# A change to a kernel

A Trainium2 kernel in raw Bass. Each change is traced through the code before it is run; then its result is given, and at the end why.

## The inputs

The reference program's inputs, by name, type and shape:

~~~text
x: float32 [32, 100, 256]
ctx_1024: float32 [32, 361, 256]
L0_xattn_Wq: float32 [256, 256]
L0_xattn_bq: float32 [256]
L0_xattn_Wk: float32 [256, 256]
L0_xattn_bk: float32 [256]
L0_xattn_Wv: float32 [256, 256]
L0_xattn_bv: float32 [256]
L0_xattn_gamma: float32 [256]
L0_xattn_beta: float32 [256]
L0_ffn_ln_g: float32 [256]
L0_ffn_ln_b: float32 [256]
L0_ffn_rW: float32 [256, 8]
L0_ffn_rb: float32 [8]
L0_ffn_W1: float32 [8, 256, 512]
L0_ffn_b1: float32 [8, 512]
L0_ffn_W2: float32 [8, 512, 256]
L0_ffn_b2: float32 [8, 256]
~~~

## The kernel

This version passes the check below. Parts that the changes do not touch are left out, as marked.

~~~python
import concourse.bass as bass
from concourse import mybir
from contextlib import ExitStack
FP32 = mybir.dt.float32
BF16 = mybir.dt.bfloat16
I32 = mybir.dt.int32
U32 = mybir.dt.uint32
ALU = mybir.AluOpType
ACT = mybir.ActivationFunctionType
AXIS = mybir.AxisListType
B, Q, D = 32, 100, 256
KEYS = 361
H, DH = 16, 16
E, HF = 8, 512
EPS = 1e-5
KT = 3
KPAD = KT * 128
LAST = KEYS - 2 * 128
PROD = [0, 0, 0, 1, 1, 2]
QPART = [0, 1, 2, 0, 1, 0]
ROWS = 16 * len(PROD)
MROW = 125
G = 4
NG = G * KT
TINY = 1e-30
FIRST = 4
X_LOADS = [slice(0, FIRST), slice(FIRST, 12), slice(12, 22), slice(22, B)]
X_PER = {-1: 0, 0: 10, 1: 10}
TAIL_FROM = B - 2
X_PARTS = [slice(0, FIRST), slice(FIRST, 12), slice(12, B)]
SCORES_LAG, GUARD_LAG, VALUES_LAG = 3, 6, 9
QPAD = 128
# ... lines 33 to 36 left out
GROUPS = [slice(0, EARLY), slice(EARLY, B)]
class Batch:
    def __init__(self, turn, c):
        self.index = turn * 3 + c if c or isinstance(turn, int) else turn * 3
        self.slot = c % 3
        self.turn = turn + c // 3 if c // 3 else turn
        self.known = isinstance(turn, int)
    def valid(self):
        return not self.known or 0 <= self.index < B
class Tile:
    def __init__(self, turn, c):
        self.known = isinstance(turn, int)
        self.base, self.c = turn, c
        self.index = turn * 4 + c if c or self.known else turn * 4
        self.slot = c % 2
        self.ring = c % 4
        self.pair = turn * 2 + c // 2 if c // 2 or self.known else turn * 2
        self.turn = turn + c // 4 if c // 4 else turn
    def later(self, n):
        return Tile(self.base, self.c + n)
def after(eng, sem, value):
    if isinstance(value, int) and value <= 0:
        return
    eng.wait_ge(sem, value)
def lagging(turn, i, s, lag):
# ... lines 62 to 73 stand in the diff
    def at(user, index):
        offset, place = users[user]
        if n.known and offset < 0 and index >= TAIL_FROM:
            place = TAIL["PE"].get(user, place)
        return (index - offset) * NG + place, list(users).index(user)
    here = n.index if n.known else 0
    others = [(at(user, m), user, m) for user in users for m in range(here - 6, here + 7) if not n.known or 0 <= m < B]
    before = [o for o in others if o[0] < at(name, here)]
    if not before:
        return None, 0
# ... lines 84 to 93 left out
def build(nc, x, ctx_t, wq_t, bq, wk_t, bk, wv_t, bv, gamma, beta, ln_g, ln_b, rw, rb, w1, b1, w2, b2,
          ident_d, route_c, sum_c, zscr, zf_d, odd_d, out):
    es = ExitStack()
    with es:
        def sem(name):
            return es.enter_context(nc.semaphore(name))
        def sb(stack, name, shape, dt=FP32):
            return stack.enter_context(nc.sbuf_tensor(name, shape, dt))
        def pb(stack, name, shape, dt=FP32):
            return stack.enter_context(nc.psum_tensor(name, shape, dt))
        x_all = sb(es, "x_all", [Q, B, D])
        logits = sb(es, "logits", [Q, B, E])
        rw_s = sb(es, "rw_s", [128, 2, E])
        rw_in = sb(es, "rw_in", [128, 2, E])
        lng_c = sb(es, "lng_c", [128, 2])
        lnb_c = sb(es, "lnb_c", [128, 2])
        b1_s = sb(es, "b1_s", [128, E, 4])
        route_const, rw_scaled, shift_done, rb_shifted, b1_loaded, b1_shift, b1_shifted = (sem(k) for k in (
            "route_const", "rw_scaled", "shift_done", "rb_shifted", "b1_loaded", "b1_shift", "b1_shifted"))
        rb_s = sb(es, "rb_s", [Q, E])
        w1_s = sb(es, "w1_s", [128, 2, E, HF])
        ident = sb(es, "ident", [128, 128])
        mean0 = sb(es, "mean0", [Q, B])
# ... lines 117 to 123 stand in the diff
        rows_written = sem("rows_written")
        memsets, pad_written = sem("memsets"), sem("pad_written")
        ln0_step = sem("ln0_step")
        stats0_done = sem("stats0_done")
        x2_stored = sem("x2_stored")
        wt = sb(es, "wt", [Q, 2, B])
        ct = sb(es, "ct", [128, 3, 2, KPAD])
        k_part = sb(es, "k_part", [128, 3, 3, 2, KPAD], BF16)
        k_rest = sb(es, "k_rest", [128, 2, KEYS])
        k_stack = sb(es, "k_stack", [128, 3, H, KPAD], BF16)
        v_raw = sb(es, "v_raw", [128, KT * H, DH])
        p_t = sb(es, "p_t", [128, 2, KT, 4 * Q])
        w2_s = k_stack[:].rearrange("p s h k -> p (s h k)")[:, 0:2 * E * 4 * D].bitcast(FP32).rearrange("p (e c f) -> p e c f", e=E, c=4)
# ... lines 137 to 144 left out
        cst, sums = carve(k_rest[0:Q].rearrange("q t k -> q (t k)"), (E + B + 128 + 1, 2 * Q))
# ... lines 146 to 168 left out
        def over_e(t):
            return t.unsqueeze(2).broadcast_to([Q, t.shape[1], E])
# ... lines 171 to 174 left out
        def route_exponentials(act, group):
            part = GROUPS[group]
            act.wait_ge(exp_asked, group + 1)
            nc.scalar.activation(pr[:, part], big1[:, part], ACT.Exp).then_inc(exp_ready, 1)
# ... lines 179 to 184 left out
        def choose(dve, group, c):
            v, part = nc.vector, GROUPS[group]
            revb = rev.unsqueeze(1).broadcast_to([Q, part.stop - part.start, E])
# ... lines 188 to 233 left out
        att = ExitStack()
        with att:
            stats0 = sb(att, "stats0", [Q, B, 6])
            ln0 = [sb(att, f"ln0_{k}", [Q, B]) for k in range(3)]
            wq_s = sb(att, "wq_s", [128, 2, D])
            wk_s = sb(att, "wk_s", [128, 2, D])
            wv_s = sb(att, "wv_s", [128, 2, D])
            bq_s = sb(att, "bq_s", [128, 2])
            bk_s = sb(att, "bk_s", [128, 2])
            bv_s = sb(att, "bv_s", [128, D])
            row_c = [sb(att, f"row_c{k}", [Q, D]) for k in range(2)]
            drow = sb(att, "drow", [Q, D])
# ... lines 246 to 252 stand in the diff
            negmax = sb(att, "negmax", [Q, 3, H])
            m_rows = sb(att, "m_rows", [Q, 3 * H], BF16)
            m_rest = sb(att, "m_rest", [Q, H])
            m_part = sb(att, "m_part", [3 * H, Q], BF16)
            ident_bf = sb(att, "ident_bf", [Q, Q], BF16)
            zt_s = sb(att, "zt_s", [128, G * Q])
            den = sb(att, "den", [Q, H])
            rden = sb(att, "rden", [Q, H])
            zn = sb(att, "zn", [Q, H, DH])
# ... lines 262 to 277 left out
            warm = sb(att, "warm", [1, 1])
            half = sb(att, "half", [Q, 2])
# ... lines 280 to 289 left out
            q_stacked = [sem(f"q_stacked{k}") for k in range(3)]
# ... lines 291 to 297 left out
            k_rest_ready, k_low_ready, q_low_ready = sem("k_rest_ready"), sem("k_low_ready"), sem("q_low_ready")
# ... lines 299 to 308 left out
            rstd0_ready, nb0_ready, td_ready, xbeta_ready = sem("rstd0_ready"), sem("nb0_ready"), sem("td_ready"), sem("xbeta_ready")
            zft_done, zft_copied, logits_done, logits_ready = sem("zft_done"), sem("zft_copied"), sem("logits_done"), sem("logits_ready")
            M_STEPS = 4
            m_high, m_mid, m_low = (m_rows[:, H * k:H * k + H] for k in range(3))
# ... lines 313 to 315 left out
                h += n
            STACK_LOADS = 16 * len(PROD)
            Z_STEPS = 3
            blk = att.enter_context(nc.Block())
            @blk.sync
            def _(sp):
                sp.dma_start(wk_s[:], wk_t).then_inc(k_const, 16)
                sp.wait_ge(pad_written, 1)
                sp.dma_start(ct[:, 0, :, 0:KEYS], ctx_t[0]).then_inc(ctx_loaded[0], 16)
                sp.dma_start(bk_s[:], bk).then_inc(k_const, 16)
# ... lines 326 to 342 stand in the diff
                    if isinstance(turn, int) and i == -1:
                        later_loads()
                    for s in range(NG):
                        early = moment(turn, i, s)
                        for n in due(turn, i, s, 4, "SP", "ctx"):
                            if n.known and n.index < 3:
                                continue
                            sp.wait_ge(v2_done, n.index - 2)
                            sp.wait_ge(v01_done, n.index - 2)
                            sp.dma_start(ct[:, n.slot, :, 0:KEYS], ctx_t[n.index]).then_inc(ctx_loaded[n.slot], 16)
                        for d in due(turn, i, s, -1, "SP", "zin"):
                            sp.wait_ge(z_stored[d.slot], 16 * d.turn + 16)
                            rows = zscr[d.slot].rearrange("h q w -> (h q w)").rearrange("(r n) -> r n", n=D)
                            sp.dma_start(z_in[:, d.slot], rows).then_inc(z_loaded[d.slot], 16)
                        for m in due(turn, i, s, 1, "SP", "max"):
                            sp.wait_ge(m_copied, m.index + 1)
                            sp.dma_start(q_stack[MROW:MROW + 3, m.slot, :, 0:Q], m_part[:]).then_inc(m_stacked[m.slot], 16)
                        for d in due(turn, i, s, -1, "SP", "zout"):
# ... lines 361 to 366 stand in the diff
                                sp.dma_start(q_stack[g:ROWS:len(PROD), w.slot].rearrange("r h k -> r (h k)"),
                                             q_part[:, w.slot, p].rearrange("p t k -> p (t k)")).then_inc(q_stacked[w.slot], 16)
                        for w in due(turn, i, s, 3, "SP", "k"):
                            sp.wait_ge(k_low_ready, w.index + 1)
                            after(sp, s_t_done, NG * w.index - NG * 2)
                            for g, p in enumerate(PROD):
                                sp.dma_start(k_stack[g:ROWS:len(PROD), w.slot].rearrange("r h k -> r (h k)"),
                                             k_part[:, w.slot, p].rearrange("p t k -> p (t k)")).then_inc(k_stacked[w.slot], 16)
                        for f in due(turn, i, s, -3, "SP", "zf"):
                            sp.wait_ge(zf_ready, f.index + 1)
                            sp.dma_start(zf_d[f.index, :, 0:D], zf_s[:, f.slot]).then_inc(zf_stored[f.slot], 16)
                            sp.wait_ge(x2_step, f.index + 1)
                            sp.dma_start(out[f.index], x_all[:, f.index]).then_inc(x2_stored, 16)
                        if early("store"):
                            store_gates(sp, 0)
                    if isinstance(turn, int) and i == 30:
                        sp.wait_ge(k_low_ready, B)
                        sp.dma_start(cst, route_c).then_inc(cst_loaded, 16)
                        sp.dma_start(sums, sum_c).then_inc(cst_loaded, 16)
                pipeline(sp, iteration, last=9)
                for k in range(3):
# ... lines 388 to 396 stand in the diff
                g = nc.gpsimd
                def inverse_deviation_x(k):
                    pool.wait_ge(ln0_step, 8 * (k + 1))
                    g.tensor_tensor(rstd0[:, X_PARTS[k]], ln0[0][:, X_PARTS[k]], half[:, 0:1].broadcast_to([Q, X_PARTS[k].stop - X_PARTS[k].start]), ALU.pow).then_inc(rstd0_ready, 1)
                inverse_deviation_x(0)
                def iteration(turn, i):
                    if isinstance(turn, int) and i == 2:
                        for k in range(4):
                            pool.wait_ge(x_loaded[k], 16)
                        pool.wait_ge(tail_const, 16 * 2)
                    for s in range(NG):
                        for b in due(turn, i, s, 1, "POOL", "m_low"):
                            pool.wait_ge(m_split, M_STEPS * b.index + 3)
                            g.tensor_tensor(m_low, m_rest[:], m_mid, ALU.subtract).then_inc(m_split, 1)
                        for e in due(turn, i, s, -2, "POOL", "xb"):
                            after(pool, y_step, 2 * e.index)
                            g.tensor_tensor(xb[:], x_all[:, e.index, :], row_c[1][:], ALU.add).then_inc(xbeta_ready, 1)
                        for b in due(turn, i, s, 1, "POOL", "m_rest"):
                            pool.wait_ge(m_split, M_STEPS * b.index + 1)
                            g.tensor_tensor(m_rest[:], negmax[:, b.slot], m_high, ALU.subtract).then_inc(m_split, 1)
                        for a in due(turn, i, s, 3, "POOL", "q_low"):
                            pool.wait_ge(qm_ready, a.index + 1)
                            g.tensor_tensor(q_part[:, a.slot, 2, :, 0:Q], q_rest[:], q_part[:, a.slot, 1, :, 0:Q], ALU.subtract).then_inc(q_low_ready, 1)
                        for e in due(turn, i, s, -2, "POOL", "y"):
# ... lines 421 to 425 left out
                        for e in due(turn, i, s, -2, "POOL", "rstd2"):
                            pool.wait_ge(var2_ready, 3 * e.index + 3)
                            g.tensor_tensor(rstd2[:], var2[:], half[:], ALU.pow).then_inc(rstd2_ready, 1)
                            pool.wait_ge(rstd2_ready, e.index + 1)
                            g.tensor_tensor(nb2[:], nmean[:].broadcast_to([Q, 2]), rstd2[:], ALU.mult).then_inc(nb2_ready, 1)
                            g.tensor_tensor(gain[:], rstd2[:, 0:1], unit[:], ALU.add).then_inc(gain_ready, 1)
                        for a in due(turn, i, s, 3, "POOL", "k_rest"):
                            pool.wait_ge(kh_ready, 2 * a.index + 2)
                            pool.wait_ge(k_full_ready, 2 * a.index + 2)
                            g.tensor_tensor(k_rest[:], k_rest[:], k_part[:, a.slot, 0, :, 0:KEYS], ALU.subtract).then_inc(k_rest_ready, 1)
                        for a in due(turn, i, s, 3, "POOL", "k_low"):
                            pool.wait_ge(km_ready, a.index + 1)
                            g.tensor_tensor(k_part[:, a.slot, 2, :, 0:KEYS], k_rest[:], k_part[:, a.slot, 1, :, 0:KEYS], ALU.subtract).then_inc(k_low_ready, 1)
                        for a in due(turn, i, s, 3, "POOL", "q_rest"):
                            pool.wait_ge(qh_ready, 2 * a.index + 2)
                            pool.wait_ge(q_full_ready, 2 * a.index + 2)
                            g.tensor_tensor(q_rest[:], q_rest[:], q_part[:, a.slot, 0, :, 0:Q], ALU.subtract).then_inc(q_rest_ready, 1)
                        for e in due(turn, i, s, -2, "POOL", "u"):
                            pool.wait_ge(td_ready, e.index + 1)
                            after(pool, y_step, 2 * e.index)
                            pool.wait_ge(z_loaded[e.slot], 16 * e.turn + 16)
                            g.tensor_tensor(u[:], z_in[:, e.slot, :], td[:], ALU.add).then_inc(u_ready, 1)
                        for e in due(turn, i, s, -2, "POOL", "rstd"):
                            pool.wait_ge(var_ready, 2 * e.index + 2)
# ... lines 450 to 457 stand in the diff
                pj_high = {"k0": (3, PLACE["PE"]["k0"]), "k1": (3, PLACE["PE"]["k1"]), "v0": (1, PLACE["PE"]["v0"]), "v1": (1, PLACE["PE"]["v1"])}
                pj_low = {"v2": (1, PLACE["PE"]["v2"]), "dt": (3, PLACE["PE"]["dt"]), "q": (3, PLACE["PE"]["q"])}
                tr_users = {"router": (-3, PLACE["PE"]["router"]), "z": (-1, PLACE["PE"]["z"]), "zft": (-3, PLACE["PE"]["zft"]), "max": (1, PLACE["PE"]["max"])}
                def wait_bank_free(users, name, n):
                    other, index = occupant_before(users, name, n)
                    if other in ("v0", "v1"):
                        pe.wait_ge(v01_biased, index + 1)
                    elif other == "v2":
                        pe.wait_ge(v2_biased, index + 1)
                    elif other == "k0":
                        pe.wait_ge(k_full_ready, 2 * index + 1)
                    elif other == "k1":
# ... lines 470 to 482 left out
                def project_keys(a, t):
                    if t == 0:
                        if a.known and a.index == 0:
# ... lines 486 to 492 left out
                def transpose_rows(a):
                    if a.known and a.index == 0:
# ... lines 495 to 497 left out
                    for c in range(2):
                        last = nc.tensor.transpose(pj[0][:, c * Q:c * Q + Q], drow[:, c * 128:c * 128 + 128], ident[0:Q, 0:Q])
# ... lines 500 to 508 left out
                def project_values(b, kt):
                    if b.known and b.index == 0:
# ... lines 511 to 513 left out
                    if kt == 2:
                        wait_bank_free(pj_low, "v2", b)
                    bank = pj[1 - kt // 2]
                    for c in range(2):
                        last = nc.tensor.matmul(bank[:, kt % 2 * D:kt % 2 * D + D], ct[:, b.slot, c, kt * 128:kt * 128 + 128],
                                                wv_s[:, c, :], start=(c == 0), stop=(c == 1))
                    if kt > 0:
                        last.then_inc((v01_done, v2_done)[kt - 1], 1)
                def score_rows(b, h):
                    if h == 0:
# ... lines 524 to 532 stand in the diff
                def max_transposed(b):
                    pe.wait_ge(m_split, M_STEPS * (b.index + 1))
                    if b.known and b.index == 0:
                        pe.wait_ge(ident_ready, 1)
                    wait_bank_free(tr_users, "max", b)
                    nc.tensor.matmul(tr[0:3 * H, 0:Q], m_rows[:], ident_bf[:], start=True, stop=True).then_inc(mt_done, 1)
                def scores(b, g):
                    if g == 0:
                        pe.wait_ge(m_stacked[b.slot], 16 * b.turn + 16)
                    after(pe, exp_done, NG * b.index + g - 1)
                    kt = g % KT
                    for j in range(4):
                        h = 4 * (g // KT) + j
                        last = nc.tensor.matmul(s_t[g % 2][:, j * Q:j * Q + Q], k_stack[:, b.slot, h, kt * 128:kt * 128 + 128],
                                                q_stack[:, b.slot, h, 0:Q], start=True, stop=True)
                    last.then_inc(s_t_done, 1)
                def values(b, quad):
# ... lines 550 to 553 left out
                    for kt in range(KT):
                        n = LAST if kt == KT - 1 else 128
                        for j in range(4):
                            last = nc.tensor.matmul(zt[32 * j:32 * j + 32, quad * Q:quad * Q + Q], v_aug[0:n, b.slot, kt * H + 4 * quad + j, :],
# ... lines 558 to 571 left out
                def router(f):
                    if f.known and f.index == 0:
# ... lines 574 to 580 left out
                def iteration(turn, i):
                    for s in range(NG):
                        early = moment(turn, i, s)
                        n, g = lagging(turn, i, s, VALUES_LAG)
                        if n.valid() and g % KT == 0:
                            values(n, g // KT)
                        for t in range(2):
                            for a in due(turn, i, s, 3, "PE", f"k{t}"):
                                project_keys(a, t)
                        n, g = lagging(turn, i, s, SCORES_LAG)
                        if n.valid():
                            scores(n, g)
                        for kt in range(3):
                            for b in due(turn, i, s, 1, "PE", f"v{kt}"):
                                project_values(b, kt)
                        for a in due(turn, i, s, 3, "PE", "dt"):
                            transpose_rows(a)
                        for f in due(turn, i, s, -3, "PE", "router"):
                            router(f)
                        b = Batch(turn, i + 1)
                        for h in ROW_SLOTS[s] if b.valid() else ():
                            score_rows(b, h)
                        for d in due(turn, i, s, -1, "PE", "z"):
                            z_rows(d)
                        for f in due(turn, i, s, -3, "PE", "zft"):
                            zf_transposed(f)
                        for a in due(turn, i, s, 3, "PE", "q"):
                            project_queries(a)
                        for b in due(turn, i, s, 1, "PE", "max"):
                            if b.known and b.index == 0:
                                pe.wait_ge(rb_shifted, 1)
                            max_transposed(b)
                        if isinstance(turn, int) and (i, s) == (-2, 6):
                            pe.wait_ge(route_const, 64)
                            for c in range(2):
                                last = nc.tensor.matmul(tr[0:Q, 0:E], lnb_c[:, c:c + 1].broadcast_to([128, Q]), rw_in[:, c], start=(c == 0), stop=(c == 1))
# ... lines 617 to 622 left out
            def _(act):
# ... lines 624 to 627 left out
                def queries_high(a):
                    act.wait_ge(q_done, a.index + 1)
                    after(act, q_stacked[a.slot], STACK_LOADS * a.turn)
                    for t in range(2):
                        nc.scalar.activation(q_part[:, a.slot, 0, t, 0:Q], pj[0][:, t * Q:t * Q + Q], ACT.Identity,
                                             bias=bq_s[:, t:t + 1]).then_inc(qh_ready, 1)
                    after(act, q_low_ready, a.index)
# ... lines 635 to 637 left out
                def keys_high(a, t):
# ... lines 639 to 645 left out
                    nc.scalar.activation(k_rest[:, t], pj[1][:, 0:KEYS], ACT.Identity,
                                         bias=bk_s[:, t:t + 1]).then_inc(k_full_ready, 1)
                def queries_middle(a):
                    act.wait_ge(q_rest_ready, a.index + 1)
                    nc.scalar.activation(q_part[:, a.slot, 1, :, 0:Q], q_rest[:], ACT.Copy).then_inc(qm_ready, 1)
                def keys_middle(a):
                    act.wait_ge(k_rest_ready, a.index + 1)
                    nc.scalar.activation(k_part[:, a.slot, 1, :, 0:KEYS], k_rest[:], ACT.Copy).then_inc(km_ready, 1)
                def normalised(b, dst, ready):
                    nc.scalar.activation(dst[:], x_all[:, b.index, :], ACT.Identity, bias=nb0[:, bass.ds(b.index, 1)],
# ... lines 656 to 660 left out
                def normalise_y(b):
# ... lines 662 to 665 left out
                    nc.scalar.activation(zf_s[:, b.slot], y[:], ACT.Identity, bias=nb2[:, 1:2], scale=rstd2[:, 1:2]).then_inc(zf_ready, 1)
                    nc.scalar.activation(x_all[:, b.index, :], y[:], ACT.Identity, bias=nb2[:, 0:1], scale=gain[:]).then_inc(x2_step, 1)
                def exponentials(b, g):
                    quad, kt = g // KT, g % KT
                    act.wait_ge(s_t_done, NG * b.index + g + 1)
                    if kt == 0:
                        after(act, pv_done, G * b.index + quad - 1)
                    nc.scalar.activation(p_t[:, quad % 2, kt, :], s_t[g % 2][:, 0:4 * Q], ACT.Exp).then_inc(exp_done, 1)
                xv = x.rearrange("b q d -> q b d")
                act.dma_start(x_all[:, X_LOADS[0], :], xv[:, X_LOADS[0], :]).then_inc(x_loaded[0], 16)
# ... lines 676 to 695 stand in the diff
                    if isinstance(turn, int) and 31 <= i < 34:
                        last = i - 2
                        act.wait_ge(s_t_done, NG * (last + 1))
                        for e in range(E)[3 * (last % 3):3 * (last % 3) + 3]:
                            act.dma_start(w2_s[:, e], w2[e].rearrange("(c p) f -> p c f", p=128)).then_inc(w2_loaded, 16)
                    if isinstance(turn, int) and i == 34:
                        act.wait_ge(pv_done, G * B)
                        act.dma_start(b2_s, b2.unsqueeze(0).broadcast_to([128, E, D])).then_inc(w2_loaded, 16)
                    if isinstance(turn, int) and i == -1:
                        for k in (2, 3):
                            act.dma_start(x_all[:, X_LOADS[k], :], xv[:, X_LOADS[k], :]).then_inc(x_loaded[k], 16)
                    for s in range(NG):
# ... lines 708 to 711 left out
                        if n.valid():
                            exponentials(n, g)
                        for a in due(turn, i, s, 3, "ACT", "drow"):
                            if a.known and a.index == 0:
                                act.wait_ge(nb0_ready, 1)
                            after(act, dt_done, a.index)
                            normalised(a, drow, d_ready)
# ... lines 719 to 731 left out
                        for b in due(turn, i, s, 1, "ACT", "max"):
                            act.wait_ge(mt_done, b.index + 1)
                            p = Batch(b.turn, b.slot - 1) if not b.known else Batch(0, b.index - 1)
                            if p.valid():
                                act.wait_ge(m_stacked[p.slot], 16 * p.turn + 16)
                            nc.scalar.activation(m_part[:], tr[0:3 * H, 0:Q], ACT.Copy).then_inc(m_copied, 1)
# ... lines 738 to 740 left out
                        for b in due(turn, i, s, 1, "ACT", "m_high"):
                            act.wait_ge(max_done, H * b.index + H)
                            after(act, mt_done, b.index)
                            nc.scalar.activation(m_high, negmax[:, b.slot], ACT.Copy).then_inc(m_split, 1)
                        for a in due(turn, i, s, 3, "ACT", "k_mid"):
                            keys_middle(a)
                        for d in due(turn, i, s, -1, "ACT", "zt"):
                            act.wait_ge(pv_done, G * d.index + G)
                            after(act, zrow_done, d.index)
                            nc.scalar.activation(zt_s[:], zt[:, 0:G * Q], ACT.Copy).then_inc(zt_copied, 1)
                        for e in due(turn, i, s, -2, "ACT", "u"):
# ... lines 752 to 757 stand in the diff
            @blk.vector
            def _(dve):
                v = nc.vector
# ... lines 761 to 766 stand in the diff
                    ins.then_inc(ln0_step, 1)
                    dve.wait_ge(ln0_step, count[0])
                def x_sums(batches):
                    for b in batches:
                        v.bn_stats(stats0[:, b, :], x_all[:, b, :]).then_inc(stats0_done, 1)
                def x_variance(k):
                    part = X_PARTS[k]
                    dve.wait_ge(stats0_done, part.stop)
                    me, mo = stats0[:, part, 1], stats0[:, part, 4]
# ... lines 776 to 784 left out
                def x_offset(k):
                    part = X_PARTS[k]
                    dve.wait_ge(rstd0_ready, k + 1)
                    v.scalar_tensor_tensor(nb0[:, part], mean0[:, part], -1.0, rstd0[:, part], ALU.mult, ALU.mult).then_inc(nb0_ready, 1)
                dve.wait_ge(x_loaded[0], 16)
                x_sums(range(B)[X_LOADS[0]])
                def values_biased(b, last):
                    after(dve, v_ready, b.index)
                    if last:
                        dve.wait_ge(v2_done, b.index + 1)
                        v.tensor_tensor(v_raw[:, 2 * H:3 * H, :].rearrange("p h d -> p (h d)"), pj[0][:, 0:D],
                                        bv_s[:, :], ALU.add).then_inc(v2_biased, 1)
                    else:
                        dve.wait_ge(v01_done, b.index + 1)
                        bias2 = bv_s[:, :].unsqueeze(1).broadcast_to([128, 2, D])
                        v.tensor_tensor(v_raw[:, 0:2 * H, :].rearrange("p (t h) d -> p t (h d)", t=2), pj[1][:, :].rearrange("p (t n) -> p t n", t=2),
# ... lines 801 to 809 left out
                def row_max(b, h):
                    dve.wait_ge(s_row_done, H * b.index + h + 1)
# ... lines 812 to 814 left out
                def guard(b, quad):
                    dve.wait_ge(exp_done, NG * b.index + KT * quad + KT)
# ... lines 817 to 824 left out
                def z_normalised(b):
                    dve.wait_ge(z_step, Z_STEPS * b.index + 2)
                    p = Batch(b.turn, b.slot - 1) if not b.known else Batch(0, b.index - 1)
                    if p.valid():
                        dve.wait_ge(z_stored[p.slot], 16 * p.turn + 16)
                    v.tensor_tensor(zn[:], heads[:, :, 0:DH], rden[:].unsqueeze(2).broadcast_to([Q, H, DH]),
# ... lines 831 to 848 left out
                def add_logits(b):
                    dve.wait_ge(logits_done, b.index + 1)
                    v.tensor_tensor(logits[:, b.index, :], tr[0:Q, 256:256 + E], rb_s[:], ALU.add).then_inc(logits_ready, 1)
# ... lines 852 to 861 left out
                def early_lanes(m):
                    c, half_part = m // 2, slice(m % 2 * EARLY // 2, (m % 2 + 1) * EARLY // 2)
# ... lines 864 to 866 left out
                    v.tensor_tensor(lane_early[:, c, half_part], lanes.unsqueeze(1).broadcast_to([Q, EARLY // 2, 128]),
                                    lane[:, c, half_part].unsqueeze(2).broadcast_to([Q, EARLY // 2, 128]), ALU.is_equal).then_inc(lanes_early, 1)
                def iteration(turn, i):
                    for s in range(NG):
                        early = moment(turn, i, s)
                        firsts, seconds = (due(turn, i, s, -2, "DVE", name) for name in ("var", "var2"))
                        for e in firsts:
                            dve.wait_ge(stats_done, 2 * e.index + 1)
                        for e in seconds:
                            dve.wait_ge(stats_done, 2 * e.index + 2)
                        n, g = lagging(turn, i, s, GUARD_LAG)
                        if n.valid() and g % KT == 0:
                            guard(n, g // KT)
                        for b in due(turn, i, s, 1, "DVE", "v"):
                            values_cleaned(b)
# ... lines 882 to 887 stand in the diff
                                if b0 == X_LOADS[k].start:
                                    dve.wait_ge(x_loaded[k], 16)
                            x_sums(range(b0, b0 + 1))
                        if isinstance(turn, int) and (i, s) == (-1, 0):
                            dve.wait_ge(route_const, 64)
                            for c in range(2):
                                v.tensor_scalar(rw_s[:, c], rw_in[:, c], lng_c[:, c:c + 1], None, ALU.mult).then_inc(rw_scaled, 1)
                            dve.wait_ge(shift_done, 1)
                            v.tensor_tensor(rb_s[:], rb_s[:], tr[0:Q, 0:E], ALU.add).then_inc(rb_shifted, 1)
                        if early("ask"):
# ... lines 898 to 914 left out
                        heads_now = ROW_SLOTS[s] if b.valid() else ()
# ... lines 916 to 927 left out
                        for d in due(turn, i, s, -1, "DVE", "z"):
                            z_denominator(d)
                            z_reciprocal(d)
                            z_normalised(d)
                        for e in due(turn, i, s, -2, "DVE", "stats"):
                            statistics(e, 0)
                        for e in due(turn, i, s, -2, "DVE", "stats2"):
                            statistics(e, 1)
                        for b in due(turn, i, s, 1, "DVE", "v01"):
                            values_biased(b, False)
                        for f in due(turn, i, s, -3, "DVE", "logits"):
                            add_logits(f)
                        for b in due(turn, i, s, 1, "DVE", "v_aug"):
# ... lines 941 to 951 stand in the diff
                        x_offset(2)
                pipeline(dve, iteration)
        ffn = ExitStack()
        with ffn:
            tile_hot = sb(ffn, "tile_hot", [Q, 4, CH, NT], BF16)
            moved = sb(ffn, "moved", [Q, 2, B, E])
            shift = sb(ffn, "shift", [Q, 2, B])
            over = sb(ffn, "over", [Q, E, B])
            ends = [sb(ffn, f"ends{k}", [Q, 4 + E]) for k in range(2)]
            past = sb(ffn, "past", [Q, NT, E])
# ... lines 962 to 994 left out
            def _(sp):
                sp.dma_start(b1_s[:], b1).then_inc(b1_loaded, 16)
                sp.wait_ge(zeros_ready, 1)
                sp.dma_start(odd_d.rearrange("b q d -> (b q d)").rearrange("(p r n) -> p r n", p=128, n=640),
                             zeros[:].unsqueeze(1).broadcast_to([128, B * Q * D // (128 * 640), 640])).then_inc(odd_zeroed, 16)
# ... lines 1000 to 1010 left out
            def _(pe):
                def shift_biases(experts):
                    for e in experts:
                        for j in range(4):
                            for c in range(2):
                                last = nc.tensor.matmul(p_y[1][:, 4 * e + j:4 * e + j + 1], w1_s[:, c, e, j * 128:j * 128 + 128],
                                                        lnb_c[:, c:c + 1], start=(c == 0), stop=(c == 1))
# ... lines 1018 to 1059 left out
                def step(k):
                    if not k.known or k.index + 2 < NT:
                        rows_transposed(k.later(2))
                    if not k.known or k.index + 1 < NT:
# ... lines 1064 to 1072 left out
            def _(act):
# ... lines 1074 to 1089 left out
                def step(k):
                    if not k.known or k.index + 2 < NT:
                        up(k.later(2))
                    if not k.known or k.index + 1 < NT:
# ... lines 1094 to 1099 left out
            def _(pool):
# ... lines 1101 to 1108 left out
                def gather(k):
                    pool.wait_ge(idx_g_ready, k.index + 1 if k.known else gathers[k.slot])
# ... lines 1111 to 1118 left out
                def step(k):
                    if not k.known or k.index + 4 < NT:
                        gather(k.later(4))
                    if k.known and k.index == 0:
                        return
                    k = k.later(-1)
                    pool.wait_ge(y_ready, k.index + 1 if k.known else scatters[k.slot])
# ... lines 1126 to 1136 left out
            def _(dve):
# ... lines 1138 to 1158 left out
                step(v.tensor_tensor(over[:], count.unsqueeze(2).broadcast_to([Q, E, B]), steps.unsqueeze(1).broadcast_to([Q, E, B]), ALU.is_gt))
# ... lines 1160 to 1166 left out
                step(v.tensor_tensor(moved[:], choice, first.unsqueeze(1).unsqueeze(1).broadcast_to([Q, 2, B, E]), ALU.mult))
                step(v.tensor_reduce(shift[:], moved[:], AXIS.X, ALU.add))
                step(v.tensor_tensor(tile_of, tile_of, shift[:], ALU.add))
                for m in range(4):
                    c, b0 = m * CH // B, m * CH % B
                    part = tile_of[:, c, b0:b0 + CH].unsqueeze(2).broadcast_to([Q, CH, NT])
                    v.tensor_tensor(tile_hot[:, m], lanes[:, 0:NT].unsqueeze(1).broadcast_to([Q, CH, NT]), part, ALU.is_equal).then_inc(tile_hot_ready, 1)
                    if m == 0:
                        v.tensor_tensor(lane_late[:], lanes.unsqueeze(1).unsqueeze(1).broadcast_to([Q, 2, LATE, 128]),
                                        lane[:, :, EARLY:].unsqueeze(3).broadcast_to([Q, 2, LATE, 128]), ALU.is_equal).then_inc(lanes_late, 1)
                    number = lanes[:, m * CH:m * CH + CH].unsqueeze(2).broadcast_to([Q, CH, NT])
                    dve.wait_ge(tile_hot_ready, m + 1)
                    v.tensor_tensor(picked[:, m, :, 0, :], tile_hot[:, m], number, ALU.mult).then_inc(number_ready, 1)
                step(v.tensor_tensor(past[:], lanes[:, 0:NT].unsqueeze(2).broadcast_to([Q, NT, E]),
                                     ends[en][:, 4:].unsqueeze(1).broadcast_to([Q, NT, E]), ALU.is_ge))
# ... lines 1182 to 1205 left out
                def weights(k):
                    e = dve.value_load(te_i[0:1, bass.ds(k.index, 1)], min_val=0, max_val=E - 1)
                    after(dve, up_done, k.index - 1)
                    for c in range(2):
                        v.tensor_scalar(w1_k[:, k.slot, c], w1_s[:, c, bass.ds(e, 1), :].rearrange("p e f -> p (e f)"), lng_c[:, c:c + 1], None, ALU.mult).then_inc(w1_copied, 1)
# ... lines 1211 to 1221 left out
                def tile_step(k):
                    if not k.known or k.index >= 1:
                        result(k.later(-1))
                    if not k.known or k.index + 2 < NT:
                        weights(k.later(2))
                        gating(k.later(2))
                    if not k.known or k.index + 6 < NT:
# ... lines 1229 to 1240 left out
                    to_gather(Tile(0, c + 4))
                tiles(dve, tile_step)
                result(Tile(0, NT - 1))
ROW_COUNTS = (2, 2, 2, 0, 2, 2, 2, 2, 2, 0, 0, 0)
PE_PLACE = {"v0": 1, "v1": 2, "v2": 0, "k0": 5, "k1": 10, "dt": 2, "q": 6, "z": 7, "zft": 3, "router": 6, "max": 12}
ACT_PLACE = {"drow": 1, "k0": 6, "k1": 11, "dt": 3, "q": 8, "q_mid": 9, "k_mid": 13, "zt": 5, "zft": 4, "td": 5, "u": 6, "y": 14, "max": 11, "m_high": 8, "m_mid": 10}
DVE_PLACE = {"stats": 4, "var": 5, "stats2": 9, "var2": 12, "v2": 0, "v01": 1, "v": 9, "logits": 6, "z": 7, "v_aug": 9}
POOL_PLACE = {"u": 2, "k_low": 13, "rstd": 3, "y": 4, "q_low": 10, "rstd2": 13, "t": 13, "k_rest": 12, "q_rest": 6, "m_rest": 9, "m_low": 11, "xb": 3}
SP_PLACE = {"zf": 1, "ctx": 5, "q": 10, "k": 11, "zout": 3, "max": 6, "zin": 10}
# ... lines 1250 to 1255 stand in the diff
    from concourse.bass_utils import run_bass_kernel_spmd
    def lay(w):
        return np.ascontiguousarray(np.asarray(w).T.reshape(2, 128, D).transpose(1, 0, 2))
    order = np.arange(D).reshape(8, 2, DH).transpose(1, 2, 0).reshape(-1)
    p = {k.replace("L0_", ""): np.asarray(v) for k, v in inputs.items()}
    ctx = p["ctx_1024"]
    arrays = {
        "x": p["x"],
        "ctx_t": np.ascontiguousarray(ctx.transpose(0, 2, 1).reshape(B, 2, 128, KEYS).transpose(0, 2, 1, 3)),
# ... lines 1265 to 1268 left out
        "ln_g": p["ffn_ln_g"].reshape(2, 128).T, "ln_b": p["ffn_ln_b"].reshape(2, 128).T, "rw": p["ffn_rW"], "rb": p["ffn_rb"],
# ... lines 1270 to 1276 left out
    args = {k: nc.dram_tensor("in_" + k, a.shape, mybir.dt.from_np(a.dtype), kind="ExternalInput").ap() for k, a in arrays.items()}
    args["zscr"] = nc.dram_tensor("zscr", [3, H, Q, DH], FP32, kind="Internal").ap()
# ... lines 1279 to 1284 left out
~~~

## The check

Each version is built for the chip and then run in the instruction-level simulator with its race detector on. The run must end, and the outputs must be finite and agree with the reference within bounds. A version can fail by a data race, a semaphore race, a deadlock, NaN or inf, wrong values, a read of memory that it has not written, or a refusal by the build. The simulator fills memory that was never written with NaN and refuses most reads of bytes that still belong to an earlier tile.

## Change 1, to the kernel above

~~~diff
--- before.py
+++ after.py
@@ -62,12 +62,18 @@
     return Batch(turn, i + (s - lag) // NG), (s - lag) % NG
 def due(turn, i, s, offset, engine, name):
     found = []
-    for tail in (False, True):
-        place = TAIL[engine].get(name, PLACE[engine][name]) if tail else PLACE[engine][name]
+    for span, table in (("middle", PLACE), ("tail", TAIL), ("start", START)):
+        place = table[engine].get(name, PLACE[engine][name])
         n = Batch(turn, i + offset - place // NG)
-        if place % NG == s and n.valid() and tail == (n.known and offset < 0 and n.index >= TAIL_FROM):
+        if place % NG == s and n.valid() and span == span_of(n, offset):
             found.append(n)
     return found
+def span_of(n, offset):
+    if n.known and offset < 0 and n.index >= TAIL_FROM:
+        return "tail"
+    if n.known and offset == 3 and n.index == 0:
+        return "start"
+    return "middle"
 def moment(turn, i, s):
     return lambda name: isinstance(turn, int) and EARLY_PLACE[name] == i * NG + s
 def occupant_before(users, name, n):
@@ -117,7 +123,7 @@
         rstd0 = sb(es, "rstd0", [Q, B])
         x_loaded = [sem(f"x_loaded{k}") for k in range(4)]
         k_const, q_const, v_const, tail_const = sem("k_const"), sem("q_const"), sem("v_const"), sem("tail_const")
-        stacks_padded, others_padded = sem("stacks_padded"), sem("others_padded")
+        stacks_padded = sem("stacks_padded")
         ident_ready = sem("ident_ready")
         w1_loaded = sem("w1_loaded")
         x2_step = sem("x2_step")
@@ -246,7 +252,7 @@
             dt_s = sb(att, "dt_s", [128, 2, Q])
             q_part = sb(att, "q_part", [128, 3, 3, 2, QPAD], BF16)
             q_rest = sb(att, "q_rest", [128, 2, Q])
-            pad_rows = sb(att, "pad_rows", [128 - ROWS, 8 * QPAD], BF16)
+            pad_col = sb(att, "pad_col", [128, 2], BF16)
             q_stack = sb(att, "q_stack", [128, 3, H, QPAD], BF16)
             v_neg = sb(att, "v_neg", [128, KT * H, DH])
             v_aug = sb(att, "v_aug", [128, 3, KT * H, 32])
@@ -326,17 +332,14 @@
                 sp.dma_start(ct[:, 1, :, 0:KEYS], ctx_t[1]).then_inc(ctx_loaded[1], 16)
                 sp.dma_start(wv_s[:], wv_t).then_inc(v_const, 16)
                 sp.dma_start(bv_s[:], bv.unsqueeze(0).broadcast_to([128, D])).then_inc(v_const, 16)
-                sp.wait_ge(rows_written, 2)
-                def pad_keys(slots, done):
-                    stack = k_stack[ROWS:128, slots].rearrange("r s h k -> r (s h k)").rearrange("r (a n) -> r a n", n=2 * KPAD)
-                    sp.dma_start(stack, pad_rows[:, 0:2 * KPAD].unsqueeze(1).broadcast_to([128 - ROWS, stack.shape[1], 2 * KPAD])).then_inc(done, 16)
-                pad_keys(slice(0, 1), stacks_padded)
-                sp.dma_start(q_stack[ROWS:128].rearrange("r s h k -> r (s h k)").rearrange("r (a n) -> r a n", n=8 * QPAD),
-                             pad_rows[:].unsqueeze(1).broadcast_to([128 - ROWS, 3 * H // 8, 8 * QPAD])).then_inc(stacks_padded, 16)
                 sp.dma_start(ct[:, 2, :, 0:KEYS], ctx_t[2]).then_inc(ctx_loaded[2], 16)
+                sp.dma_start(rw_in[:], rw.rearrange("(c p) e -> p c e", p=128)).then_inc(route_const, 16)
+                sp.dma_start(rb_s[:], rb.unsqueeze(0).broadcast_to([Q, E])).then_inc(route_const, 16)
+                sp.dma_start(lng_c[:], ln_g).then_inc(route_const, 16)
+                sp.dma_start(lnb_c[:], ln_b).then_inc(route_const, 16)
+                sp.dma_start(x_all[:, X_LOADS[1], :], x.rearrange("b q d -> q b d")[:, X_LOADS[1], :]).then_inc(x_loaded[1], 16)
                 sp.wait_ge(pad_written, 3)
                 def later_loads():
-                    pad_keys(slice(1, 3), others_padded)
                     for dst, src in zip(row_c, (gamma, beta)):
                         sp.dma_start(dst[:], src.unsqueeze(0).broadcast_to([Q, D])).then_inc(tail_const, 16)
                 def iteration(turn, i):
@@ -361,6 +364,8 @@
                             sp.wait_ge(z_step, Z_STEPS * d.index + Z_STEPS)
                             sp.dma_start(zscr[d.slot].rearrange("h q w -> q h w"), zn[:]).then_inc(z_stored[d.slot], 16)
                         for w in due(turn, i, s, 3, "SP", "q"):
+                            if w.known and w.index == 0:
+                                continue
                             sp.wait_ge(q_low_ready, w.index + 1)
                             after(sp, s_t_done, NG * w.index - NG * 2)
                             for g, p in enumerate(QPART):
@@ -388,9 +393,10 @@
                     sp.wait_ge(zf_stored[k], 16 * len(range(k, B, 3)))
             @blk.gpsimd
             def _(pool):
-                nc.gpsimd.memset(pad_rows[:], 1.0).then_inc(rows_written, 1)
+                nc.gpsimd.memset(pad_col[ROWS:128], 1.0).then_inc(rows_written, 1)
                 pool.wait_ge(rows_written, 1)
-                nc.gpsimd.memset(pad_rows[0:MROW - ROWS], 0.0).then_inc(rows_written, 1)
+                nc.gpsimd.memset(pad_col[ROWS:MROW], 0.0).then_inc(rows_written, 1)
+                pool.wait_ge(rows_written, 2)
                 for n, (dst, fill) in enumerate(((half[:], -0.5), (unit[:], 1.0), (v_aug[:, :, :, DH:32], 0.0), (v_aug[:, :, :, DH:DH + 1], 1.0))):
                     nc.gpsimd.memset(dst, fill).then_inc(memsets, 1)
                     pool.wait_ge(memsets, n + 1)
@@ -450,8 +456,8 @@
                             g.tensor_tensor(rstd[:], var[:], half[:, 0:1], ALU.pow).then_inc(rstd_ready, 1)
                             pool.wait_ge(rstd_ready, e.index + 1)
                             g.tensor_tensor(nb[:], nmean[:], rstd[:], ALU.mult).then_inc(nb_ready, 1)
-                    if isinstance(turn, int) and i in (-3, 1):
-                        inverse_deviation_x({-3: 1, 1: 2}[i])
+                    if isinstance(turn, int) and i in (-1, 1):
+                        inverse_deviation_x({-1: 1, 1: 2}[i])
                 pipeline(pool, iteration, first=2)
             @blk.tensor
             def _(pe):
@@ -524,9 +530,9 @@
                         pe.wait_ge(q_stacked[b.slot], STACK_LOADS * b.turn + STACK_LOADS)
                         pe.wait_ge(k_stacked[b.slot], STACK_LOADS * b.turn + STACK_LOADS)
                     if h == 0 and b.known and b.index == 0:
-                        pe.wait_ge(stacks_padded, 32)
+                        pe.wait_ge(stacks_padded, 2)
                     if h == 0 and b.known and b.index == 1:
-                        pe.wait_ge(others_padded, 16)
+                        pe.wait_ge(stacks_padded, 4)
                     after(pe, max_done, H * b.index + h - 1)
                     nc.tensor.matmul(s_row[h % 2][:, 0:KEYS], q_stack[0:MROW, b.slot, h, :],
                                      k_stack[0:MROW, b.slot, h, 0:KEYS], start=True, stop=True).then_inc(s_row_done, 1)
@@ -676,20 +682,15 @@
                 act.dma_start(ident[:], ident_d).then_inc(q_const, 16)
                 act.dma_start(wq_s[:], wq_t).then_inc(q_const, 16)
                 act.dma_start(bq_s[:], bq).then_inc(q_const, 16)
-                act.dma_start(x_all[:, X_LOADS[1], :], xv[:, X_LOADS[1], :]).then_inc(x_loaded[1], 16)
-                act.dma_start(rw_in[:], rw.rearrange("(c p) e -> p c e", p=128)).then_inc(route_const, 16)
-                act.dma_start(rb_s[:], rb.unsqueeze(0).broadcast_to([Q, E])).then_inc(route_const, 16)
-                act.dma_start(lng_c[:], ln_g).then_inc(route_const, 16)
-                act.dma_start(lnb_c[:], ln_b).then_inc(route_const, 16)
-                act.wait_ge(rows_written, 2)
-                nc.scalar.activation(warm[:], pad_rows[0:1, 0:1], ACT.Exp)
+                act.wait_ge(memsets, 1)
+                nc.scalar.activation(warm[:], half[0:1, 0:1], ACT.Exp)
                 act.wait_ge(k_const, 32)
                 def iteration(turn, i):
                     if isinstance(turn, int) and i == -3:
                         act.wait_ge(q_const, 48)
                         nc.scalar.activation(ident_bf[:], ident[0:Q, 0:Q], ACT.Copy).then_inc(ident_ready, 1)
-                    if isinstance(turn, int) and i in (1, 2):
-                        act.wait_ge(nb0_ready, i + 1)
+                    if isinstance(turn, int) and i in (1, 4):
+                        act.wait_ge(nb0_ready, {1: 2, 4: 3}[i])
                     if isinstance(turn, int) and 27 <= i < 31:
                         for e in (2 * (i - 27), 2 * (i - 27) + 1):
                             act.dma_start(w1_s[:, :, e, :], w1[e].rearrange("(c p) f -> p c f", p=128)).then_inc(w1_loaded, 16)
@@ -752,6 +753,12 @@
                             normalise_u(e)
                         for a in due(turn, i, s, 3, "ACT", "q_mid"):
                             queries_middle(a)
+                        if isinstance(turn, int) and (i, s) == (-3, 4):
+                            act.wait_ge(pad_written, 3)
+                            act.wait_ge(q_low_ready, 1)
+                            for g, p in enumerate(QPART):
+                                act.dma_start(q_stack[g:ROWS:len(PROD), 0].rearrange("r h k -> r (h k)"),
+                                              q_part[:, 0, p].rearrange("p t k -> p (t k)")).then_inc(q_stacked[0], 16)
                         if early("exp"):
                             route_exponentials(act, 0)
                 pipeline(act, iteration, first=2)
@@ -761,6 +768,12 @@
                 v.memset(ct[:, :, :, KEYS:KPAD], 0.0).then_inc(pad_written, 1)
                 v.memset(k_part[:, :, :, :, KEYS:KPAD].rearrange("p a s t k -> p (a s t) k"), 0.0).then_inc(pad_written, 1)
                 v.memset(q_part[:, :, :, :, Q:QPAD].rearrange("p a s t k -> p (a s t) k"), 0.0).then_inc(pad_written, 1)
+                dve.wait_ge(rows_written, 2)
+                pad = pad_col[ROWS:128].bitcast(FP32)
+                def pad_stack(stack):
+                    words = stack.bitcast(FP32)
+                    v.tensor_copy(words, pad.broadcast_to([128 - ROWS, words.shape[1]])).then_inc(stacks_padded, 1)
+                pad_stack(k_stack[ROWS:128, 0].rearrange("r h k -> r (h k)"))
                 count = [0]
                 def step0(ins):
                     count[0] += 1
@@ -882,6 +895,9 @@
                         if isinstance(turn, int) and i == -3 and s == 0:
                             x_variance(0)
                             x_offset(0)
+                            pad_stack(q_stack[ROWS:128].rearrange("r s h k -> r (s h k)"))
+                            for k in (1, 2):
+                                pad_stack(k_stack[ROWS:128, k].rearrange("r h k -> r (h k)"))
                         if isinstance(turn, int) and i in (-1, 0, 1) and s < X_PER[i]:
                             b0 = 12 + sum(X_PER[j] for j in range(-1, i)) + s
                             for k in (2, 3):
@@ -941,11 +957,11 @@
                             values_merged(b)
                         for b in due(turn, i, s, 1, "DVE", "v2"):
                             values_biased(b, True)
-                    if isinstance(turn, int) and i == -3:
+                    if isinstance(turn, int) and i == -1:
                         dve.wait_ge(x_loaded[1], 16)
                         x_sums(range(B)[X_LOADS[1]])
                         x_variance(1)
-                    if isinstance(turn, int) and i == -2:
+                    if isinstance(turn, int) and i == 0:
                         x_offset(1)
                     if isinstance(turn, int) and i == 1:
                         x_variance(2)
@@ -1250,6 +1266,7 @@
 PLACE = {"PE": PE_PLACE, "ACT": ACT_PLACE, "DVE": DVE_PLACE, "POOL": POOL_PLACE, "SP": SP_PLACE}
 EARLY_PLACE = {"ask": 375, "exp": 383, "prob": 385, "choose0": 387, "choose1": 392, "gates": 395, "sum": 396, "prefix": 401, "local": 401, "lanes0": 401, "lanes1": 404, "lanes2": 404, "lanes3": 404, "store": 402}
 TAIL = {"PE": {"z": 8, "zft": 5, "router": 7}, "ACT": {"td": 15, "u": 8, "y": 10, "zft": 5}, "DVE": {"z": 8, "stats": 5, "var": 7, "stats2": 8, "logits": 9}, "POOL": {"u": 3, "rstd": 4, "xb": 2, "y": 7, "rstd2": 12}, "SP": {"zout": 9, "zf": 3}}
+START = {"PE": {"k0": 0, "k1": 1}, "ACT": {"k0": 0, "drow": 1, "k1": 1, "dt": 2, "q": 3, "k_mid": 3, "q_mid": 3}, "DVE": {}, "POOL": {"k_rest": 5, "k_low": 7}, "SP": {}}
 def kernel(**inputs):
     import numpy as np
     import concourse.bacc as bacc
~~~

### Trace

1. The diff, hunk by hunk.
- `due` gains a third span, "start", through `span_of`, with table `START` (batch 0 at offset 3).
- `others_padded` goes; `stacks_padded` now counts by 1.
- `pad_rows` becomes `pad_col` [128, 2] BF16.
- SP loses the pad DMAs and takes over the `route_const` loads and `X_LOADS[1]`. It skips the "q" stacking of batch 0.
- Pool memsets `pad_col` and waits on `rows_written` 2.
- `inverse_deviation_x(1)` moves from i = -3 to i = -1.
- PE waits become `stacks_padded` 2 and 4.
- ACT loses those loads, warms on `half`, waits `nb0_ready` at i = 1 and 4, and stacks q for batch 0 at (-3, 4).
- DVE writes the pads with `tensor_copy`. `X_LOADS[1]` sums and `x_variance(1)` move from i = -3 to i = -1; `x_offset(1)` moves from -2 to 0.

2. Does `due` still place each batch once? For batch 0 at offset 3 only "start" matches; for known tail batches with a negative offset only "tail". With a symbolic turn, `n.known` is False and "middle" is returned before any index comparison. Every engine has a `START` entry. Placement closes.

3. Does the start schedule stall at i = -3?
- PE runs k0 at s=0, k1 at s=1, dt at 2, q at 6.
- ACT runs k0 at 0, drow and k1 at 1, dt at 2, then q, `k_mid` and `q_mid` at 3.
- Pool runs `k_rest` at 5, `q_rest` at 6, `k_low` at 7, `q_low` at 10.

ACT's `k_mid` needs Pool's `k_rest`, which needs only k0 and k1 from ACT. `q_mid` needs `q_rest`, which needs `qh_ready` 2 from ACT's q. At (-3, 4) ACT waits `q_low_ready` 1, and Pool's path there needs nothing from ACT after s=3. drow needs `nb0_ready` 1, from DVE at (-3, 0), which needs Pool's call of `inverse_deviation_x(0)` before its loop. No cycle appears. The bodies of `project_keys` and part of `keys_high` are left out.

4. Do the PE bank tables, which still use `PLACE`, disagree with `START`? For k1 of batch 0 the tables give the predecessor k0 of batch 0 (-36+5 before -36+10), and the actual order is 0 before 1. For v0 of batch 0 the predecessor is k1 of batch 1, which did not move. The order is the same.

5. The pad source: `memset(pad_col[ROWS:128], 1.0)` covers partitions 96..127, then 96..124 become 0 after `rows_written` 1. DVE waits `rows_written` 2 before reading. `pad_col[ROWS:128].bitcast(FP32)` is [32, 1]. The k slot is 16·384 = 6144 bf16 = 3072 words; q_stack is 3·16·128 = 6144 bf16 = 3072 words. Rows 125..127 hold 0x3F803F80, a normal fp32 number, so an fp32 copy keeps both bf16 ones. Operands are SBUF to SBUF, legal for VectorE.

6. The counts on `stacks_padded`: k slot 0 gives 1, q_stack gives 2, k slots 1 and 2 give 3 and 4. Batch 0 waits 2 and batch 1 waits 4; batch 2 follows on the same PE stream. SP's write of `m_part` into q_stack rows 125..127 waits `m_copied`, which follows batch 0's row scores and so the q pad. Stack loads touch rows 0..95 only. The pads are ordered.

7. `q_stacked[0]` now takes 6·16 = 96 from ACT and later 96 from SP for batch 3. SP waits `s_t_done` 36-24 = 12, meaning batch 0's scores are done, and PE waited for 96 before those. The two sets of increments do not mix.

8. ACT's warm read: `memsets` 1 follows the write of `half`, and nothing printed rewrites it. `route_const` still totals 64, and readers wait for 64. `x_loaded[1]` still gets one 16.

9. The moved statistics: does the wait in `x_variance(1)` still mean what it did? The writer is `v.bn_stats(stats0[:, b, :], ...).then_inc(stats0_done, 1)`, and the reader's guard is `dve.wait_ge(stats0_done, part.stop)` with `part.stop` = 12. That wait means "batches 0..11 done" only if the sums run in batch order.

Before: 0..3 in the prelude (count 4), then 4..11 at the end of i = -3 (count 12). Exact.

After: 0..3 give 4. At i = -1, `if isinstance(turn, int) and i in (-1, 0, 1) and s < X_PER[i]` runs with b0 = 12 + s for s = 0..9, so batches 12..21 bring the count to 14. Only then, after the `s` loop of i = -1, come `x_loaded[1]` and `x_sums` of 4..11, counts 15..22. `x_variance(1)` then waits for 12, which was met by batch 19's increment.

10. Does anything else order `stats0[:, 4:12]`? The next lines of `x_variance` take `me, mo = stats0[:, part, 1], stats0[:, part, 4]`; lines 776 to 784 are left out, but the first arithmetic on these must read them. Between `x_sums` and that read stand only the `x_loaded[1]` wait, which precedes the sums, and the now vacuous wait of 12. The Trainium skill's VectorE page says the drain after an op does not make a same-engine read-after-write safe without a semaphore, and records stale tail reads. Batch 11's `bn_stats`, whose increment is the 22nd, is immediately followed by a reader that has waited for the 12th. The kernel elsewhere guards such pairs, as in `dve.wait_ge(ln0_step, count[0])`. This pair is unordered on every schedule.

11. The remaining places. `x_variance(2)` waits 32 and the total is 4+10+8+10 = 32, so it is sound. `x_offset(1)` waits `rstd0_ready` 2, given by Pool at the end of i = -1 after `ln0_step` 16. ACT's `nb0_ready` 2 at i = 1 precedes drow of batch 4 (i = 1, s = 1); 3 at i = 4 precedes batch 12 at i = 9. Both are in time, and DVE reaches each without ACT's later iterations as far as printed.

12. Weighing. Padding, start table, q stacking and moved loads close. The stats wait of step 9 is certain: the count is met by batches 12..19 while the values read are those of 4..11. The race detector should report the read of `stats0` in `x_variance(1)` against the `bn_stats` writes, early, at i = -1. Values in an in-order simulation could be right, so wrong values rank below. Forecast: a data race.

Verdict before the run: it fails with a data race (chance of passing: 5 in 100).

### Result

The version passed the check. It also gave the right result on a Trainium2 chip.

## Why change 1 passed

A near version failed with a data race:

~~~text
RaceCondition: Serialization hazard (Pool instruction with Q7 core 0 writing SBUF partitions 96-111 then Pool instruction with Q7 core 6 writing SBUF partitions 96-111): the earlier instruction is Pool instruction #6 and engine Pool is only synchronized with Pool instructions through #5 when the current instruction issues; two Q7 cores both reading, or both writing, the same 16 SBUF partitions at the same time can corrupt data and hang the Pool engine (seen on trn2 hardware). Make the Pool engine wait for the earlier instruction's completion before it issues the current one.
Earlier instruction:
[cut]
~~~

From that version to this one:

~~~diff
--- before.py
+++ after.py
@@ -397,4 +397,5 @@
                 pool.wait_ge(rows_written, 1)
                 nc.gpsimd.memset(pad_col[ROWS:MROW], 0.0).then_inc(rows_written, 1)
+                pool.wait_ge(rows_written, 2)
                 for n, (dst, fill) in enumerate(((half[:], -0.5), (unit[:], 1.0), (v_aug[:, :, :, DH:32], 0.0), (v_aug[:, :, :, DH:DH + 1], 1.0))):
                     nc.gpsimd.memset(dst, fill).then_inc(memsets, 1)
~~~

The riskiest place is Pool's start. `memset(pad_col[ROWS:MROW], 0.0)` starts at partition 96, and cores are counted from the operand's start, so core 0 writes 96-111. The first memset of the following loop fills `half`, declared `[Q, 2]`: it starts at 0, and core 6 writes partitions 96-99. The bytes differ, but two Q7 cores write within the same 16 partitions.

The added `pool.wait_ge(rows_written, 2)` makes Pool wait for the second `pad_col` memset before it issues the one on `half`. The near version differs only by lacking it, and its message reports core 0 then core 6 on 96-111. The text is cut, but core 0 on 96-111 means a start at 96, core 6 there means a start at 0, and the first `pad_col` memset is already waited for, so the pair is these two; the later memsets in the loop are separated by `pool.wait_ge(memsets, n + 1)`. The rule comes from the message: Pool must wait for the earlier instruction's completion. The GPSIMD page of the Trainium skill agrees that consecutive Pool instructions are no barrier between cores.

In the kernel before the change `pad_rows` had 32 partitions and started at 0, as `half` does, so each shared block had the same core and no such wait was needed.

The race forecast for `stats0` is absent: `X_PER` gives no sums at i = -1, so count 12 means batches 0..11.

The trace in hindsight. Step 9 went wrong. It ran `s < X_PER[i]` at i = -1 for s = 0..9 without looking up the constant, which is printed: `X_PER = {-1: 0, 0: 10, 1: 10}`. No sum runs there. The prelude gives 4, `x_sums(range(B)[X_LOADS[1]])` brings the count to 12, and `dve.wait_ge(stats0_done, part.stop)` waits for exactly 12. Batches 12..21 follow at i = 0 and 22..31 at i = 1.

Step 10's "vacuous wait" and step 12's certainty fall with it. Step 11 reaches 32 by the right sum, but its terms are in the wrong order: 4, 8, 10, 10.

The new Pool wait was listed in step 1 and never examined. Step 5 looked at `pad_col` only for its values and for DVE's read; the start partition 96 beside the start 0 of `half` was visible in the printed shapes.

To carry over. When sums or other counted work are moved between iterations, look up the table that says how many run in each before calling a wait vacuous. When a Pool operand's start partition moves, check whether its neighbour on Pool reaches the same 16 partitions through another core, and find the wait between them.
